# A change to a kernel

A Trainium2 kernel in Tile. Each change is traced through the code before it is run; then its result is given, and at the end why.

## The inputs

The reference program's inputs, by name, type and shape:

~~~text
x: float32 [3125, 64]
src: int32 [100000]
dst: int32 [100000]
edge_attr_128: float32 [100000, 128]
edge_attr_64: float32 [100000, 64]
edge_type_32: int32 [100000]
L0_gnn_relation_weight: float32 [32, 64, 64]
L0_gnn_res_w1: float32 [64, 64]
L0_gnn_res_w2: float32 [64, 64]
L2_gnn_W_f: float32 [256, 64]
L2_gnn_b_f: float32 [64]
L2_gnn_W_s: float32 [256, 64]
L2_gnn_b_s: float32 [64]
L3_gnn_W1l: float32 [64, 320]
L3_gnn_b1l: float32 [320]
L3_gnn_W1r: float32 [64, 320]
L3_gnn_b1r: float32 [320]
L3_gnn_att1: float32 [5, 64]
L3_gnn_bias1: float32 [64]
L3_gnn_W2l: float32 [64, 320]
L3_gnn_b2l: float32 [320]
L3_gnn_W2r: float32 [64, 320]
L3_gnn_b2r: float32 [320]
L3_gnn_att2: float32 [5, 64]
L3_gnn_bias2: float32 [64]
L3_gnn_Wfc: float32 [64, 64]
L3_gnn_bfc: float32 [64]
~~~

## The kernel

This version passes the check below. Parts that the changes do not touch are left out, as marked.

~~~python
from contextlib import ExitStack
from types import SimpleNamespace
import numpy as np
import concourse.bass as bass
import concourse.tile as tile
from concourse import mybir
from concourse.bass import ds
from concourse._compat import with_exitstack
F32 = mybir.dt.float32
I32 = mybir.dt.int32
I16 = mybir.dt.int16
U8 = mybir.dt.uint8
BF = mybir.dt.bfloat16
AF = mybir.ActivationFunctionType
OP = mybir.AluOpType
AX = mybir.AxisListType
ET = mybir.EngineType
PSUM = bass.MemoryType.PSUM
DRAM = bass.MemoryType.DRAM
P = 128
D = 64
R = 32
H = 5
T = 4
EC = T * P
UNROLL = 8
LN_EPS = 1e-5
NEG = -1e30
# ... lines 29 to 35 stand in the diff
MASK = 2.0 ** 100
@with_exitstack
def any_order(ctx: ExitStack, tc: tile.TileContext, a: dict, out: bass.AP):
    nc = tc.nc
    N = out.shape[0]
    NP = a["x"].shape[0]
    NB = NP // P
    NC = a["src"].shape[1]
    NBD = NB + 1
    WJ = -(-(NB * NC + UNROLL) // P)
    NW = WJ * P
    const = ctx.enter_context(tc.tile_pool(name="const", bufs=1))
    dram = ctx.enter_context(tc.tile_pool(name="dram", bufs=1, space=DRAM))
    iota_i = const.tile([P, P], I32)
    nc.gpsimd.iota(iota_i, pattern=[[1, P]], base=0, channel_multiplier=0)
    iota = const.tile([P, P], F32)
    nc.vector.tensor_copy(iota, iota_i)
    pcol_i = const.tile([P, 1], I32)
    nc.gpsimd.iota(pcol_i, pattern=[[0, 1]], base=0, channel_multiplier=1)
    pcol = const.tile([P, 1], F32)
    nc.vector.tensor_copy(pcol, pcol_i)
    ident = const.tile([P, P], F32)
    nc.vector.tensor_scalar(ident, iota, pcol, None, op0=OP.is_equal)
    neg_col = const.tile([P, 1], F32)
    nc.vector.memset(neg_col, NEG)
    bcol = const.tile([P, NBD], F32)
    nc.vector.tensor_scalar(bcol, iota[:, :NBD], float(P), None, op0=OP.mult)
    nc.vector.memset(bcol[:, NB:], -float(P))
    src = const.tile([P, NC, T], I32)
    nc.sync.dma_start(src, a["src"])
    dst = const.tile([P, NC, T], F32)
    wl = const.tile([1, 2, NW], I32)
    total = const.tile([1, 1], I32)
    deg = const.tile([P, NB], F32)
    x = const.tile([P, NB, D], F32)
    nc.sync.dma_start(x, a["x"].rearrange("(b p) d -> p b d", p=P))
    att_pool = ExitStack()
    att_ix = att_pool.enter_context(tc.tile_pool(name="att_ix", bufs=1))
    six = att_ix.tile([P, NC, T], I32)
    dix = att_ix.tile([P, NC, T], I32)
    table0 = dram.tile([R * NP, 2 * D], F32)
    with tc.tile_pool(name="prep", bufs=1) as prep, tc.tile_pool(name="prep_ps", bufs=1, space=PSUM) as pps:
# ... lines 78 to 83 left out
        nc.vector.tensor_scalar(typ_f, typ, float(NP), None, op0=OP.mult)
        nc.vector.tensor_tensor(six, typ_f, src, op=OP.add)
        nc.vector.tensor_tensor(typ_f, typ_f, dst, op=OP.add)
        nc.vector.tensor_scalar(dix, typ_f, 2.0, None, op0=OP.mult)
        HC = NC // 2
        rows_i = prep.tile([HC, 2, EC], I32)
        nc.scalar.dma_start(rows_i, a["dst_rows"].rearrange("(h p) k -> p h k", p=HC))
        rows = prep.tile([HC, 2, EC], F32)
        nc.vector.tensor_copy(rows, rows_i)
        ends = prep.tile([HC, 2, 2], F32)
        nc.vector.tensor_reduce(ends[:, 0, :], rows, AX.X, OP.min)
        nc.vector.tensor_reduce(ends[:, 1, :], rows, AX.X, OP.max)
        eps_ = pps.tile([P, 2, NC], F32)
        for s in range(2):
            for h in range(2):
                nc.tensor.transpose(eps_[:, s, h * HC:(h + 1) * HC], ends[:, s, h:h + 1].to_broadcast([HC, P]),
                                    ident[:HC, :HC])
# ... lines 101 to 103 left out
        nc.vector.tensor_scalar(lo, pcol, float(P), None, op0=OP.mult)
        hi = prep.tile([P, 1], F32)
        nc.vector.tensor_scalar(hi, lo, float(P), None, op0=OP.add)
# ... lines 107 to 141 left out
        step = prep.tile([P, NB], F32)
# ... lines 143 to 150 left out
        wt = prep.tile([P, WJ], F32)
# ... lines 152 to 165 left out
    def item_regs(i, u):
        def load(row, engines, top):
            return nc.values_load(wl[0:1, row, ds(i + u, 1)], engines=engines, min_val=0, max_val=top,
                                  skip_runtime_bounds_check_because="the list is clamped")
# ... lines 170 to 172 left out
    def gather(pool, ix, c, tables, width, tag):
        it = pool.tile([P, T], I32, tag=tag + "_ix")
        nc.gpsimd.tensor_copy(it, ix[:, ds(c, 1), :].rearrange("p o t -> p (o t)"))
        g = pool.tile([P, T, width], F32, tag=tag)
        for t in range(T):
            nc.gpsimd.indirect_dma_start(
                out=g[:, t, :], out_offset=None, in_=tables,
                in_offset=bass.IndirectOffsetOnAxis(ap=it[:, t:t + 1], axis=0))
        return g
# ... lines 182 to 185 left out
        m = work.tile([P, T, P], F32, tag="ends")
# ... lines 187 to 189 left out
    def ends_t_of(work, psum, m, mask):
# ... lines 191 to 197 left out
        neg = work.tile([P, T, P], F32, tag="neg")
        nc.scalar.activation(neg, pt, AF.Identity, bias=neg_col, scale=-NEG)
        return mt, neg
    def new_max(work, psum, logits, h, neg, old, new):
# ... lines 202 to 204 left out
        junk = work.tile([P, T, P], F32, tag="junk", bufs=2)
# ... lines 206 to 230 left out
    def transposed(pool, psum, v):
        vt = pool.tile([D + 1, NP], F32, tag="vt")
        nc.vector.memset(vt[D:D + 1, :], 1.0)
        for b0 in range(0, NB, 4):
            n = min(4, NB - b0)
            pv = psum.tile([D, 4, P], F32, tag="pv", bufs=2)
# ... lines 237 to 240 left out
    with tc.tile_pool(name="t0", bufs=1) as t0, tc.tile_pool(name="t0w", bufs=3) as t0w, \
            tc.tile_pool(name="t0p", bufs=4, space=PSUM) as t0p:
        xt = t0.tile([D, NP], F32)
# ... lines 244 to 247 left out
        for b in range(NB):
            st = t0w.tile([P, R, 2 * D], F32)
# ... lines 250 to 259 left out
    with tc.tile_pool(name="a0", bufs=1) as a0:
# ... lines 261 to 265 left out
        with tc.tile_pool(name="w0", bufs=3) as work, tc.tile_pool(name="p0", bufs=1, space=PSUM) as psum:
            def attention(c, b):
                gs = gather(work, six, c, table0, 2 * D, "gs")
                gd = gather(work, dix, c, halves, D, "gd")
                ef = work.tile([P, T, D], F32)
                nc.sync.dma_start(ef, a["ef64"][ds(c, 1)].rearrange("o p t d -> (o p) t d"))
                m = ends_of(work, c, b)
                mt, neg = ends_t_of(work, psum, m, True)
# ... lines 274 to 276 left out
                att = work.tile([P, T, 1], F32)
# ... lines 278 to 291 left out
                po = psum.tile([P, D + 2], F32)
# ... lines 293 to 299 left out
        with tc.tile_pool(name="n0", bufs=1) as work, tc.tile_pool(name="n0w", bufs=3) as roll, \
                tc.tile_pool(name="np0", bufs=2, space=PSUM) as psum:
# ... lines 302 to 328 left out
    with tc.tile_pool(name="a1", bufs=1) as a1:
# ... lines 330 to 340 left out
        with tc.tile_pool(name="w1", bufs=4) as work, tc.tile_pool(name="p1", bufs=4, space=PSUM) as psum:
            for step_ in range(4):
# ... lines 343 to 345 left out
                def propagate(c, b):
                    g = gather(work, src, c, table1, D, "g")
                    m = ends_of(work, c, b)
                    po = psum.tile([P, D], F32)
# ... lines 350 to 357 left out
        with tc.tile_pool(name="n1", bufs=1) as work:
            nc.vector.tensor_tensor(x, x, y, op=OP.add)
            layernorm(work, x, x)
    with tc.tile_pool(name="a2", bufs=1) as a2:
# ... lines 362 to 372 left out
        with tc.tile_pool(name="n2", bufs=1) as work, tc.tile_pool(name="np2", bufs=2, space=PSUM) as psum:
# ... lines 374 to 382 left out
        with tc.tile_pool(name="w2", bufs=3) as work, tc.tile_pool(name="p2", bufs=2, space=PSUM) as psum:
            def convolve(c, b):
# ... lines 385 to 408 left out
                po = psum.tile([P, D], F32)
# ... lines 410 to 414 left out
        with tc.tile_pool(name="n2b", bufs=1) as work:
# ... lines 416 to 419 left out
    HD = H * D
    K = D + 1
    with tc.tile_pool(name="a3", bufs=1) as a3:
# ... lines 423 to 429 left out
        for layer in (1, 2):
# ... lines 431 to 436 left out
            bias = a3.tile([P, D], F32)
# ... lines 438 to 445 left out
            with tc.tile_pool(name="n3", bufs=1) as work, tc.tile_pool(name="n3w", bufs=3) as roll, \
                    tc.tile_pool(name="np3", bufs=2, space=PSUM) as psum:
                vt = transposed(work, psum, x if layer == 1 else hid)
                for b in range(NB):
# ... lines 450 to 453 left out
                    xl = roll.tile([P, HD], F32)
# ... lines 455 to 463 left out
            with tc.tile_pool(name="w3", bufs=2) as work, tc.tile_pool(name="p3", bufs=1, space=PSUM) as psum:
                def attend(c, b):
                    g = gather(work, src, c, table3, HD, "g")
                    m = ends_of(work, c, b)
                    mt, neg = ends_t_of(work, psum, m, True)
# ... lines 469 to 489 left out
                    po = psum.tile([P, H, K], F32)
# ... lines 491 to 498 left out
            with tc.tile_pool(name="n3b", bufs=1) as work:
# ... lines 500 to 512 left out
        with tc.tile_pool(name="n4", bufs=1) as work, tc.tile_pool(name="np4", bufs=2, space=PSUM) as psum:
# ... lines 514 to 528 left out
class Background:
    def __init__(self, lanes=1, rest=0):
        self.tasks, self.lanes, self.rest = [], lanes, rest
    def add(self, *tasks):
        self.tasks += [[task, 0] for task in tasks]
    def add_next(self, *tasks):
        self.tasks[self.lanes:self.lanes] = [[task, 0] for task in tasks]
    def step(self, n=1):
        for _ in range(n):
            for entry in self.tasks[:self.lanes]:
                if entry[1]:
                    entry[1] -= 1
                    continue
                got = next(entry[0], self)
                if got is self:
                    self.tasks.remove(entry)
                elif got:
                    entry[1] = self.rest
# ... lines 547 to 549 left out
    def step(self, n=1):
        for _ in range(n):
            for stream in self.streams:
                stream.step()
# ... lines 554 to 556 left out
def split(nc, hi, mid, lo, v, r1):
    for _ in split_steps(nc, hi, mid, lo, v, r1):
        pass
# ... lines 560 to 562 left out
    nc.vector.tensor_tensor(r1, v, hi, op=OP.subtract)
# ... lines 564 to 566 left out
    nc.vector.tensor_tensor(lo, r1, mid, op=OP.subtract)
    yield 1
def rsqrt_steps(nc, y, v, t, n_steps=4):
    nc.vector.tensor_scalar(t.bitcast(I32), v.bitcast(I32), 1, None, op0=OP.arith_shift_right)
# ... lines 571 to 588 left out
def in_order(ctx: ExitStack, tc: tile.TileContext, a: dict, out: bass.AP, s0, stop=None):
    nc = tc.nc
    N = out.shape[0]
    NP = a["x"].shape[0]
    NB = NP // P
    NC = a["src"].shape[1]
    NG = NC // G
    E = s0.E
    x, src, rel, pcols, ident, ident_b, high = s0.x, s0.src, s0.rel, s0.pcols, s0.ident, s0.ident_b, s0.high
    const = ctx.enter_context(tc.tile_pool(name="const", bufs=1))
    dram = ctx.enter_context(tc.tile_pool(name="dram", bufs=1, space=DRAM))
    RUNS = some_blocks(NB)
    ones3 = const.tile([P, P], BF)
    nc.vector.memset(ones3, 0.0)
    nc.vector.memset(ones3[:3], 1.0)
    third, fifth = (const.tile([P, 1], F32, name=f"over{k}") for k in (3, 5))
    over_i = const.tile([P, 1], I32)
    for v, k in ((third, 21846.0), (fifth, 13108.0)):
        nc.vector.tensor_scalar(over_i, pcols[:, 0:1], k, None, op0=OP.mult)
        nc.vector.tensor_scalar(over_i, over_i, 16, None, op0=OP.arith_shift_right)
        nc.vector.tensor_copy(v, over_i)
    def window_regs(engines, g):
        _, regs = nc.values_load_multi_w_load_instructions(
            s0.win[0:1, g * G:(g + 1) * G], engines=engines, min_val=0, max_val=N - 1,
            skip_runtime_bounds_check_because="every edge ends in a node")
        return regs
    def gather(out_, table, index, c, t):
        if c * EC + t * P < E:
            nc.gpsimd.indirect_dma_start(out=out_, out_offset=None, in_=table,
                                         in_offset=bass.IndirectOffsetOnAxis(ap=index[:, c, t:t + 1], axis=0))
        else:
            nc.gpsimd.memset(out_, 0)
    def norm_steps(pool, v, b0, b1, o, more=None):
# ... lines 622 to 641 left out
        for i in range(n):
            nc.vector.tensor_scalar(o[:, b0 + i, :], v[:, b0 + i, :], mv[:, i, 0:1], rs[:, 0, i:i + 1],
                                    op0=OP.subtract, op1=OP.mult)
# ... lines 645 to 647 left out
        nc.sync.dma_start(out[:full * P].rearrange("(b p) d -> p b d", p=P), v[:, :full, :])
        if N % P:
            nc.sync.dma_start(out[full * P:], v[:N % P, full, :])
    def rows_of(t, b0, b1):
        return t[b0 * P:b1 * P].rearrange("(b p) d -> p b d", p=P)
    table0, sums0 = s0.table0, s0.sums0
    dinv = const.tile([P, NB], F32)
    dinv2 = const.tile([P, NB], F32)
    steps = ExitStack()
    l1 = steps.enter_context(tc.tile_pool(name="l1", bufs=1))
    parts0 = l1.tile([P, NB, 3, D], BF)
    c8 = l1.tile([P, NB, NP], U8)
    for b in (0, NB - 1):
        nc.vector.memset(c8[:, :, b * P:(b + 1) * P], 0.0)
# ... lines 662 to 762 stand in the diff
            for t in range(T):
                nc.tensor.transpose(pl[:, t, :], grp[g]["rep"][:, t].rearrange("p j n -> p (j n)"), ident)
            grp[g]["pl"] = pl
        def masks(g):
# ... lines 767 to 775 stand in the diff
            s = grp[g]
            res = s["res"]
            pt = work.tile([P, T, P], F32, bufs=1)
            nc.vector.tensor_tensor_reduce(pt.rearrange("p t e -> p (t e)"), s["pl"].rearrange("p t e -> p (t e)"),
                                           s["neg"], 1.0, high, OP.add, OP.min, res[:, D:D + 1])
            nc.scalar.activation(pt, pt, AF.Exp, bias=res[:, D:D + 1], scale=-1.0, accum_out=res[:, D + 1:D + 2])
            s["pt"] = pt
        def turn_back(g):
            pb = psum.tile([P, T, P], F32)
            for t in range(T):
                nc.tensor.transpose(pb[:, t, :], grp[g]["pt"][:, t, :], ident)
            pw = work.tile([P, T, P], F32, bufs=1)
            nc.scalar.activation(pw, pb, AF.Copy)
            grp[g]["pw"] = pw
        def gather_up(g):
# ... lines 791 to 804 stand in the diff
        def finish0(b0, b1):
            n = b1 - b0
            v = bgp.tile([P, 2, 6, SW], F32, name="v")[:, :, :n]
            w = bgp.tile([P, 2, 6], F32, name="w")[:, :, :n]
            d = bgp.tile([P, 2, 6], F32, name="d")[:, :, :n]
            hs = bgp.tile([P, 6, 2, D], F32)
            xb = x[:, b0:b1, :]
            yield from [None] * 8
            for i in range(2):
                nc.scalar.dma_start(v[:, i], rows_of(sums0[i], b0, b1))
            yield from [None] * 8
            nc.vector.tensor_tensor(d[:, 0], v[:, 0, :, D], v[:, 1, :, D], op=OP.min)
            yield
            nc.vector.tensor_tensor(w, d[:, 0:1].to_broadcast([P, 2, n]), v[:, :, :, D], op=OP.subtract)
# ... lines 819 to 829 left out
            nc.vector.tensor_tensor(w, w, d[:, 1:2].to_broadcast([P, 2, n]), op=OP.mult)
            yield
            for i in range(2):
                nc.vector.tensor_tensor(v[:, i, :, :D], v[:, i, :, :D], w[:, i, :, None].to_broadcast([P, n, D]), op=OP.mult)
# ... lines 834 to 840 left out
            for b in range(b0, b1):
                pt = psum.tile([P, P], F32, tag="bg")
                nc.tensor.transpose(pt, hs[:, b - b0].rearrange("p s d -> p (s d)"), ident)
                yield 1
                ht = bgp.tile([P, P], F32)
                nc.scalar.activation(ht, pt, AF.Copy)
                yield 1
                pr = psum.tile([P, 2, D], F32, tag="bg")
                nc.tensor.matmul(pr, ht, res_w, start=True, stop=True)
                yield 1
                q = bgp.tile([P, 2, D], F32)
                nc.scalar.activation(q, pr, AF.Copy, scale=0.01)
# ... lines 853 to 858 left out
            cnt = d[:, 0]
            nc.vector.tensor_tensor(cnt, v[:, 0, :, D + 2], v[:, 1, :, D + 2], op=OP.add)
            yield
            nc.vector.tensor_scalar(d[:, 1], cnt, 1.0, None, op0=OP.max)
            yield
            di = dinv[:, b0:b1]
            yield from norm_steps(bgp, x, b0, b1, x, more=(d[:, 1], di))
            nc.vector.scalar_tensor_tensor(di, cnt, 0.0, di, op0=OP.is_gt, op1=OP.mult)
            yield
            nc.vector.tensor_tensor(dinv2[:, b0:b1], di, di, op=OP.mult)
            yield
            y = hs[:, :n, 0, :]
            nc.vector.tensor_tensor(y, xb, di[:, :, None].to_broadcast([P, n, D]), op=OP.mult)
            yield
# ... lines 873 to 895 stand in the diff
            bg.step()
            if i % 2 == 0 and g >= 0:
                softmax(g)
            bg.step()
            if i + 1 < NPR:
# ... lines 901 to 913 stand in the diff
                turn_back(g)
            if i % 2 and g >= 0:
# ... lines 916 to 921 stand in the diff
        steps.close()
        return
    def loads(pool, name, shape, src_ap, eng=None):
        t = pool.tile(shape, F32, name=name)
        (eng or nc.sync).dma_start(t, src_ap)
        return t
    def weight_steps(room, w2, b3, parts, cols):
        a1, a2, a3, bs = parts
        r1 = room.tile([P, cols], F32, name="r1", tag=f"r1_{cols}")
        lo = room.tile([P, cols], BF, name="lo", tag=f"lo_{cols}")
        yield from split_steps(nc, a1, a2, lo, w2, r1)
        nc.vector.tensor_copy(a3[:D], a1[:D])
        nc.vector.tensor_copy(a3[D:], lo[D:])
        yield
        b_p = [room.tile([3, cols], BF, name=f"b_p{i}", tag=f"b_p{i}_{cols}") for i in range(3)]
        yield from split_steps(nc, *b_p, b3, r1[:3])
        nc.vector.memset(bs, 0.0)
        nc.vector.tensor_scalar(bs[:3], b_p[0], ident[:3, 0:1], None, op0=OP.mult)
        yield
        for i in (1, 2):
            nc.vector.scalar_tensor_tensor(bs[:3], b_p[i], ident[:3, i:i + 1], bs[:3], op0=OP.mult, op1=OP.add)
            yield
    def weight_tiles(pool, cols, name):
        return [pool.tile([P, cols], BF, name=f"{name}{i}") for i in range(4)]
    def stack_steps(psum, vp, i, vt, bufs=1):
        pt = psum.tile([P, 2, P], BF, name="pvt", tag="bg", bufs=bufs)
# ... lines 948 to 950 left out
        nc.scalar.activation(vt, pt, AF.Copy)
        yield 1
    def part_steps(vp, v, r1):
        yield from split_steps(nc, vp[:, :, 0, :], vp[:, :, 1, :], vp[:, :, 2, :], v, r1)
        nc.vector.tensor_copy(vp[:, :, 3, :], vp[:, :, 0, :])
        yield 1
    def product(ps, vt, w):
        nc.tensor.matmul(ps, vt[:, 0, :], w[0], start=True, stop=False)
        nc.tensor.matmul(ps, vt[:, 0, :], w[1], start=False, stop=False)
        nc.tensor.matmul(ps, vt[:, 1, :], w[2], start=False, stop=False)
        nc.tensor.matmul(ps, ones3, w[3], start=False, stop=True)
    D2 = 2 * D
    HD = H * D
    K2 = D + 2
    HC = H * K2
    GW = D + 3 * HC // 2
    HN = H * W
    table2 = dram.tile([NP, D2], F32)
    win2 = dram.tile([NP * 3, D], I32)
    sums2 = [dram.tile([NP, D], F32, name=f"sums2_{i}") for i in range(2)]
    sums3 = [[dram.tile([NP * H, SW], F32, name=f"sums3_{layer}{i}") for i in range(2)] for layer in (1, 2)]
    KEEP = 2
    with tc.tile_pool(name="a1", bufs=1) as a1, tc.tile_pool(name="w1", bufs=3) as work, \
            tc.tile_pool(name="b1", bufs=1) as bgp, tc.tile_pool(name="p1", bufs=1, space=PSUM) as psum, \
# ... lines 975 to 977 left out
        parts = [parts0, a1.tile([P, NB, 3, D], BF, name="parts1")]
        keep = a1.tile([P, KEEP, NB, P], BF)
        wp = weight_tiles(a1, 2 * D2, "cgw")
        bg = Background(2)
# ... lines 982 to 993 left out
        def norm2(b0, b1):
            yield from norm_steps(bgp, x, b0, b1, x)
            vp = bgp.tile([P, 6, 4, D], BF, name="vp", bufs=2)
            r1 = bgp.tile([P, 6, D], F32, name="vr1", bufs=2)
# ... lines 998 to 1028 left out
        def sum_up(k):
            old = parts[k // NB % 2]
            cv = cvs.pop(k)
            ps = psum.tile([P, 3, D], F32, bufs=3)
# ... lines 1033 to 1037 left out
        def after_steps(k):
            step, b = divmod(k, NB)
            ps = pss.pop(k)
# ... lines 1041 to 1051 left out
        def after(k, all_of_it=False):
# ... lines 1053 to 1089 left out
    def weights3(room, layer):
        s = gat[layer - 1]
        att = room.tile([P, H, D], F32, name="att")
# ... lines 1093 to 1125 left out
    def pre3(pool, psum, layer, v, b0, b1):
# ... lines 1127 to 1130 left out
        r1 = pool.tile([P, 6, D], F32, name="vr1")
        yield from part_steps(vp[:, :n], v[:, b0:b1, :], r1[:, :n])
        for i in range(n):
# ... lines 1134 to 1136 left out
            row = pool.tile([P, 3, HC // 2], I32, name="row")
# ... lines 1138 to 1154 left out
    with tc.tile_pool(name="w2", bufs=2) as work, tc.tile_pool(name="b2", bufs=1) as bgp, \
            tc.tile_pool(name="p2", bufs=2, space=PSUM) as psum, ExitStack() as order:
# ... lines 1157 to 1164 left out
        st, grp = {}, {}
        ends, starts = Background(), Background()
        bg = Streams(ends, starts)
        for layer in (1, 2):
            starts.add(weights3(bgp, layer))
        def group(g):
            relr = work.tile([P, G * EC], I16)
# ... lines 1172 to 1176 left out
            nc.vector.tensor_scalar(m3, s["relr"], third, None, op0=OP.is_equal)
# ... lines 1178 to 1181 left out
        def load(c):
            g = c // G
            if c % G == 0:
                group(g)
            et = work.tile([P, T, P], F32, bufs=5)
            nc.sync.dma_start(et, a["ef128T"][:, c, :].rearrange("k (t e) -> k t e", t=T))
            gz = work.tile([P, T, D2], F32, bufs=6)
            for t in range(T):
                gather(gz[:, t, :], table2, src, c, t)
            xw = wins2[c % len(wins2)]
            nc.sync.dma_start(xw[:75], win2[ds(grp[g]["ends"][c % G] * 3, 75)])
            st[c] = dict(et=et, gz=gz, xw=xw)
# ... lines 1194 to 1221 left out
        def gather_up(c):
            g = grp[c // G]
            j = c % G
            if j == 0:
                po = psum.tile([P, D], F32)
                g["po"] = po
            for t in range(T):
                nc.tensor.matmul(g["po"][j * 32:(j + 1) * 32, :], g["m"][:, j, t, :], st[c]["gate"][:, t, :],
                                 start=(t == 0), stop=(t == T - 1))
# ... lines 1231 to 1234 left out
            nc.vector.tensor_copy(res, s["po"])
# ... lines 1236 to 1286 left out
    K = D + 1
# ... lines 1288 to 1293 left out
    def attend(layer):
        s3 = gat[layer - 1]
        v = x if layer == 1 else hid
        with tc.tile_pool(name="w3", bufs=2) as work, tc.tile_pool(name="b3", bufs=1) as bgp, \
                tc.tile_pool(name="p3", bufs=1, space=PSUM) as psum, tc.manual_schedule():
# ... lines 1299 to 1307 left out
            bias = bgp.tile([P, D], F32)
            nc.sync.dma_start(bias, a[f"gat_bias{layer}"].to_broadcast([P, D]))
            st, grp = {}, {}
            ends, starts = Background(rest=3), Background(rest=3)
# ... lines 1312 to 1314 left out
            def group(g):
                relr = work.tile([P, G * EC], I16)
                nc.sync.dma_start(relr, s0.rel_d[g * G:(g + 1) * G].rearrange("(o j) k -> o (j k)", o=1).to_broadcast([P, G * EC]))
                m3 = work.tile([P, G * EC], BF)
                neg = work.tile([P, G * EC], BF)
# ... lines 1320 to 1325 left out
            def load(c):
                if c % G == 0:
                    group(c // G)
                gx = work.tile([P, T, GW], I32, bufs=7)
                for t in range(T):
                    gather(gx[:, t, :], s3.table, src, c, t)
                xw = wins3[c % len(wins3)]
                nc.sync.dma_start(xw[:75], s3.win[ds(grp[c // G]["ends"][c % G] * 3, 75)])
                st[c] = dict(gx=gx, xw=xw)
# ... lines 1335 to 1359 left out
            def spread(c):
                rep = work.tile([P, T, W, H], F32)
# ... lines 1362 to 1366 left out
                    nc.tensor.transpose(pl[:, t, :], st[c]["rep"][:, t].rearrange("p n h -> p (n h)"), ident)
                st[c]["pl"] = pl
            def softmax(c):
                s, j = st[c], c % G
                res = work.tile([HN, SW], F32, bufs=6)
# ... lines 1372 to 1377 left out
            def turn_back(c):
# ... lines 1379 to 1381 left out
                pw = work.tile([P, T, HN], F32)
                nc.scalar.activation(pw, pb, AF.Copy)
                st[c]["pw"] = pw
            def gather_up(c):
                s = st[c]
                po = psum.tile([HN, D], F32, name="po", tag="back")
                gxf = s["gx"].bitcast(F32)
                for t in range(T):
                    nc.tensor.matmul(po, s["pw"][:, t, :], gxf[:, t, :D], start=(t == 0), stop=(t == T - 1))
# ... lines 1391 to 1395 left out
            def finish3(b0, b1):
# ... lines 1397 to 1433 left out
                for i in range(n):
# ... lines 1435 to 1447 left out
                    at = bgp.tile([P, 3, P], F32, name="at")
# ... lines 1449 to 1456 left out
                    po = psum.tile([P, D], F32, name="po3", tag="ends")
# ... lines 1458 to 1472 left out
            def last(b0, b1):
                n = b1 - b0
                vp = bgp.tile([P, RUN3, 4, D], BF, name="vp")
                r1 = bgp.tile([P, RUN3, D], F32, name="vr1")
# ... lines 1477 to 1485 left out
                yield from norm_steps(bgp, x, b0, b1, x)
# ... lines 1487 to 1493 left out
            for i in range(-AHEAD, NC + 3):
                at = lambda off: 0 <= i + off < NC
                if at(AHEAD):
                    load(i + AHEAD)
# ... lines 1498 to 1533 left out
                while runs and i - 2 >= done_after(N, E, runs[0][1]):
                    ends.add(finish3(*runs.pop(0)))
# ... lines 1536 to 1540 left out
            finish(hid)
            return
@with_exitstack
def gnn_stack_kernel(ctx: ExitStack, tc: tile.TileContext, a: dict, out: bass.AP, edges, stop=None):
    nc = tc.nc
    N = out.shape[0]
    NP = a["x"].shape[0]
    NB = NP // P
    NC = a["src"].shape[1]
    HC = NC // 2
    const = ctx.enter_context(tc.tile_pool(name="lists", bufs=1))
    dram = ctx.enter_context(tc.tile_pool(name="lists_d", bufs=1, space=DRAM))
    s = SimpleNamespace(E=edges)
    s.rel_d = dram.tile([NC, EC], I16, name="rel_d")
# ... lines 1555 to 1581 stand in the diff
    nc.vector.memset(s.high, HIGH)
    s.x = const.tile([P, NB, D], F32, name="x")
# ... lines 1584 to 1629 stand in the diff
            t = prep.tile([HC, 2, EC], I32, name=name)
            nc.scalar.dma_start(t, rows.rearrange("(p h) k -> p h k", h=2))
            return t
        r = load("r", a["dst_rows_up"][:NC])
        nxt = load("nxt", a["dst_rows_up"][1:])
        typ = load("typ", a["type_rows"])
        least = prep.tile([HC, 2], F32)
        nc.scalar.dma_start(least, a["least"].rearrange("(p h) -> p h", h=2))
        r0 = r[:, :, 0:1]
        win_i = prep.tile([HC, 2, 1 + T], I32)
        nc.vector.tensor_copy(win_i[:, :, 0:1], r0)
        start = prep.tile([HC, 2, T], F32)
        nc.vector.tensor_scalar(start, r.rearrange("p h (t e) -> p h t e", t=T)[:, :, :, 0], float(NP - 8), None,
                                op0=OP.min)
        nc.vector.tensor_scalar(win_i[:, :, 1:], start, float(R), None, op0=OP.mult)
# ... lines 1645 to 1649 left out
        nc.vector.tensor_tensor(rel, r, r0.to_broadcast([HC, 2, EC]), op=OP.subtract)
        rel_i = prep.tile([HC, 2, EC], I16)
# ... lines 1652 to 1654 left out
        for h in range(2):
            nc.vector.tensor_tensor(trel[:, h].rearrange("p (t e) -> p t e", t=T), r[:, h].rearrange("p (t e) -> p t e", t=T),
                                    start[:, h, :, None].to_broadcast([HC, T, P]), op=OP.subtract)
# ... lines 1658 to 1666 left out
        nc.vector.tensor_scalar(real, r, float(PAD), None, op0=OP.is_lt)
        nc.vector.scalar_tensor_tensor(b2, rel, float(W), real, op0=OP.is_ge, op1=OP.mult)
# ... lines 1669 to 1672 left out
        nc.vector.tensor_scalar(gap, nxt[:, :, 0], float((NB - 1) * P - 1), None, op0=OP.min)
        nc.vector.tensor_tensor(gap, gap, first, op=OP.subtract)
        nc.vector.scalar_tensor_tensor(bad[:, :, 0], gap, float(W - 1), bad[:, :, 0], op0=OP.is_gt, op1=OP.add)
        nc.vector.scalar_tensor_tensor(bad[0:1, 0, 0:1], first[0:1, 0:1], float(P - 1), bad[0:1, 0, 0:1], op0=OP.is_gt, op1=OP.add)
# ... lines 1677 to 1682 left out
        nb_ps = psum.tile([1, 1], F32, tag="ps")
        nc.tensor.matmul(nb_ps, bad_c, ones, start=True, stop=True)
        nc.vector.tensor_scalar(bad_i, nb_ps, 1.0, None, op0=OP.min)
        nc.vector.scalar_tensor_tensor(trel, trel, float(R), typ, op0=OP.mult, op1=OP.add)
        key_i = prep.tile([HC, 2, EC], I16)
# ... lines 1688 to 1699 left out
        nc.vector.scalar_tensor_tensor(s.six, s.src, float(R), etype, op0=OP.mult, op1=OP.add)
# ... lines 1701 to 1706 left out
        nc.vector.scalar_tensor_tensor(s.hi_key, rel_f, float(NB), tmp, op0=OP.mult, op1=OP.add)
# ... lines 1708 to 1717 left out
def lay_out(inputs):
# ... lines 1719 to 1749 left out
    up = np.concatenate([dst, PAD + np.arange((nch + 1) * EC - e, dtype=dst.dtype)])
# ... lines 1751 to 1791 left out
~~~

## The check

Each version is built for the chip and then run in the instruction-level simulator with its race detector on. The run must end, and the outputs must be finite and agree with the reference within bounds. A version can fail by a data race, a semaphore race, a deadlock, NaN or inf, wrong values, a read of memory that it has not written, or a refusal by the build. The simulator fills memory that was never written with NaN and refuses most reads of bytes that still belong to an earlier tile. Tile gives a tile its slot at its first write; tiles of one tag take their slots in the order in which the code first writes them, while other ready work may be reordered; a deadlock over slots is found when the kernel is built.

## Change 1, to the kernel above

~~~diff
--- before.py
+++ after.py
@@ -29,7 +29,6 @@
 BIG = 4096.0
 W = 25
 G = 4
-RW = 2 * D + 32
 SW = D + 4
 PAD = 4096
 HIGH = 1e29
@@ -662,101 +661,97 @@
     with tc.tile_pool(name="w0", bufs=2) as work, tc.tile_pool(name="b0", bufs=1) as bgp, \
             tc.tile_pool(name="p0", bufs=1, space=PSUM) as psum, tc.manual_schedule():
         NPR = NC // 2
-        st, grp = {}, {}
-        bg = Background()
+        st, grp, cnt = {}, {}, {}
+        bg = Background(rest=2)
         res_w = bgp.tile([P, 2, D], F32)
         nc.vector.memset(res_w, 0.0)
         for i in range(2):
             nc.scalar.dma_start(res_w[i * D:(i + 1) * D, i, :], a["res_w"][i * D:(i + 1) * D])
+        p32_far = bgp.tile([P, 1], F32)
+        nc.vector.tensor_scalar(p32_far, pcols[:, 3:4], -MASK, None, op0=OP.mult)
         def load(p):
-            key = work.tile([P, 2 * EC], I16, bufs=3)
+            key = work.tile([P, 2 * EC], I16)
             nc.scalar.dma_start(key, s0.key_d[2 * p:2 * p + 2].rearrange("(o j) k -> o (j k)", o=1).to_broadcast([P, 2 * EC]))
-            ef = work.tile([P, 2, T, D], F32, bufs=3)
+            ef = work.tile([P, 2, T, D], F32)
             nc.scalar.dma_start(ef, a["ef64"][2 * p:2 * p + 2].rearrange("j p t d -> p j t d"))
-            gss, wts = [], []
-            for c in (2 * p, 2 * p + 1):
+            gs = work.tile([P, 2, T, 2 * D], F32, bufs=5)
+            wts = []
+            for jj in range(2):
+                c = 2 * p + jj
                 _, regs = nc.values_load_multi_w_load_instructions(
                     s0.wins[0:1, c, :], engines=[ET.SP], min_val=0, max_val=(NP - 8) * R,
                     skip_runtime_bounds_check_because="the list is clamped")
-                wt = work.tile([P, T, 2, 96], I32, bufs=4)
+                wt = work.tile([P, T, 2, 2 * D], F32, bufs=4)
                 for t in range(T):
-                    nc.sync.dma_start(wt[:, t], table0[ds(regs[t], 2 * P), 0:96].rearrange("(k p) w -> p k w", p=P))
-                gs = work.tile([P, T, RW], I32, bufs=10)
+                    nc.sync.dma_start(wt[:, t], table0[ds(regs[t], 2 * P)].rearrange("(p k) w -> p k w", k=2))
                 for t in range(T):
-                    gather(gs[:, t, :], table0, s0.six, c, t)
-                gss.append(gs)
+                    gather(gs[:, jj, t, :], table0, s0.six, c, t)
                 wts.append(wt)
-            st[p] = dict(key=key, ef=ef, gs=gss, wt=wts)
+            st[p] = dict(key=key, ef=ef, gs=gs, wt=wts)
             if p % 2 == 0:
                 relr = work.tile([P, EC], I16)
                 nc.scalar.dma_start(relr, s0.rel_d[2 * p:2 * p + G, None, :].to_broadcast([G, 32, EC]))
                 att = work.tile([P, T, G], F32)
                 grp[p // 2] = dict(relr=relr, att=att, gs=[])
-            grp[p // 2]["gs"] += gss
+            grp[p // 2]["gs"].append(gs)
         def ends_of(p):
-            oh = work.tile([P, 2, 2 * EC], BF)
-            for k in range(2):
-                nc.vector.tensor_scalar(oh[:, k], st[p]["key"], pcols[:, k:k + 1], None, op0=OP.is_equal)
-            st[p]["oh"] = oh
-        def sources_of(p):
-            st[p]["cnt"] = []
-            for c in (2 * p, 2 * p + 1):
-                lo1 = work.tile([P, T, P], BF)
-                nc.vector.tensor_tensor(lo1, s0.iota_b[:, None, :].to_broadcast([P, T, P]),
-                                        s0.lo_key[:, c, :, None].to_broadcast([P, T, P]), op=OP.is_equal)
-                hi1 = work.tile([P, T, W * NB], BF)
-                for t in range(T):
-                    nc.vector.tensor_scalar(hi1[:, t, :], s0.iota_w, s0.hi_key[:, c, t:t + 1], None, op0=OP.is_equal)
-                st[p]["cnt"].append((lo1, hi1))
+            st[p]["oh"] = []
+            for jj in range(2):
+                oh = work.tile([P, 2, EC], F32, bufs=3)
+                for k in range(2):
+                    nc.vector.tensor_scalar(oh[:, k], st[p]["key"][:, jj * EC:(jj + 1) * EC], pcols[:, 1 + k:2 + k], None,
+                                            op0=OP.is_equal)
+                st[p]["oh"].append(oh)
         def project(p):
             s = st[p]
             gd = psum.tile([P, 2, T, D], F32, bufs=2)
             for jj in range(2):
-                wtb = s["wt"][jj].bitcast(BF)
+                nc.tensor.matmul(gd[:, jj], ident, s["ef"][:, jj], start=True, stop=False)
                 for t in range(T):
                     for k in range(2):
-                        for i in range(3):
-                            nc.tensor.matmul(gd[:, jj, t, :], s["oh"][:, k, jj * EC + t * P:jj * EC + (t + 1) * P],
-                                             wtb[:, t, k, i * D:(i + 1) * D],
-                                             start=(k == 0 and i == 0), stop=(k == 1 and i == 2))
-            tr = psum.tile([P, 2, T, D], F32)
-            for jj in range(2):
-                gsb = s["gs"][jj].bitcast(BF)
-                for i in range(3):
-                    nc.tensor.matmul(tr[:, jj], s0.minus_b, gsb[:, :, i * D:(i + 1) * D], start=(i == 0), stop=(i == 2))
-            s["gd"], s["tr"] = gd, tr
+                        nc.tensor.matmul(gd[:, jj, t, :], s["oh"][jj][:, k, t * P:(t + 1) * P],
+                                         s["wt"][jj][:, t, k, :D], start=False, stop=(t == T - 1 and k == 1))
+            s["gd"] = gd
         def tanh(p):
             s = st[p]
             th = work.tile([P, 2, T, D], F32)
-            nc.vector.tensor_tensor(th, s["gd"], s["ef"], op=OP.add)
-            nc.scalar.activation(th, th, AF.Tanh)
+            nc.scalar.activation(th, s["gd"], AF.Tanh)
             s["th"] = th
         def times(p):
             s = st[p]
-            nc.vector.tensor_tensor(s["th"], s["th"], s["tr"], op=OP.mult)
+            nc.vector.tensor_tensor(s["th"], s["th"], s["gs"][:, :, :, :D], op=OP.mult)
         def sums(p):
             j = p % 2 * 2
             nc.vector.tensor_reduce(grp[p // 2]["att"][:, :, j:j + 2].rearrange("p t j -> p j t"), st[p]["th"], AX.X, OP.add)
-        def count_edges(p, jj):
-            c = 2 * p + jj
-            lo1, hi1 = st[p]["cnt"][jj]
-            if c % G == 0:
-                grp[p // 2]["ends"] = window_regs([ET.DVE, ET.Activation], p // 2)
-            end = grp[p // 2]["ends"][c % G]
-            for h, (n0, n1) in enumerate(((0, 13), (13, W))):
-                pc = psum.tile([P, 13 * NB], F32, bufs=2)
+        def sources_of(c):
+            lo1 = work.tile([P, T, P], BF)
+            hi1 = work.tile([P, T, W * NB], BF)
+            for t in range(T):
+                nc.vector.tensor_scalar(lo1[:, t, :], s0.iota_i, s0.lo_key[:, c, t:t + 1], None, op0=OP.is_equal)
+                nc.vector.tensor_scalar(hi1[:, t, :], s0.iota_w, s0.hi_key[:, c, t:t + 1], None, op0=OP.is_equal)
+            cnt[c] = lo1, hi1
+        def count_edges(c):
+            lo1, hi1 = cnt[c]
+            cnt[c] = []
+            for n0, n1 in ((0, 13), (13, W)):
+                pc = psum.tile([P, 13 * NB], F32, bufs=3)
                 pv = pc[:, :(n1 - n0) * NB]
                 for t in range(T):
                     nc.tensor.matmul(pv, lo1[:, t, :], hi1[:, t, n0 * NB:n1 * NB], start=(t == 0), stop=(t == T - 1))
-                pv = pv.rearrange("p (n s) -> p s n", s=NB)
-                if h == 0:
+                cnt[c].append((n0, n1, pv.rearrange("p (n s) -> p s n", s=NB)))
+        def keep_counts(c):
+            if c % G == 0:
+                grp[c // G]["ends"] = window_regs([ET.DVE, ET.Activation], c // G)
+            end = grp[c // G]["ends"][c % G]
+            for n0, n1, pv in cnt.pop(c):
+                if n0 == 0:
                     c0 = c8[:, :, ds(end, 1)]
                     nc.vector.tensor_tensor(c0, c0, pv[:, :, 0:1], op=OP.add)
                     pv, n0 = pv[:, :, 1:], 1
                 nc.scalar.activation(c8[:, :, n0:][:, :, ds(end, n1 - n0)], pv, AF.Copy)
         def spread(g):
             rep = work.tile([P, T, G, 32], F32, bufs=1)
-            nc.scalar.activation(rep, grp[g]["att"][:, :, :, None].to_broadcast([P, T, G, 32]), AF.Copy)
+            nc.scalar.activation(rep, grp[g]["att"][:, :, :, None].to_broadcast([P, T, G, 32]), AF.Copy, scale=-1.0)
             grp[g]["rep"] = rep
         def turn(g):
             pl = psum.tile([P, T, P], F32)
@@ -767,9 +762,9 @@
             s = grp[g]
             res = work.tile([P, SW], F32)
             neg = work.tile([P, EC], BF, bufs=1)
-            nc.vector.tensor_scalar(neg, s["relr"], pcols[:, 2:3], MASK, op0=OP.not_equal, op1=OP.mult)
+            nc.scalar.activation(neg, s["relr"], AF.Abs, scale=MASK, bias=p32_far)
             junk = work.tile([P, EC], BF, bufs=1)
-            nc.vector.tensor_scalar(junk, s["relr"], pcols[:, 2:3], 0.0, op0=OP.is_equal, op1=OP.add,
+            nc.vector.tensor_scalar(junk, s["relr"], pcols[:, 3:4], 0.0, op0=OP.is_equal, op1=OP.add,
                                     accum_out=res[:, D + 2:D + 3])
             s["res"], s["neg"] = res, neg
         def softmax(g):
@@ -791,14 +786,14 @@
             s = grp[g]
             po = psum.tile([P, D], F32, tag="pl")
             for j in range(G):
-                gf = s["gs"][j].bitcast(F32)
+                gf = s["gs"][j // 2][:, j % 2]
                 for t in range(T):
-                    nc.tensor.matmul(po[j * 32:(j + 1) * 32, :], s["pw"][:, t, j * 32:(j + 1) * 32], gf[:, t, 96:],
+                    nc.tensor.matmul(po[j * 32:(j + 1) * 32, :], s["pw"][:, t, j * 32:(j + 1) * 32], gf[:, t, D:],
                                      start=(t == 0), stop=(t == T - 1))
             s["po"] = po
         def put(g):
             s = grp.pop(g)
-            nc.vector.tensor_copy(s["res"][:, :D], s["po"])
+            nc.scalar.activation(s["res"][:, :D], s["po"], AF.Copy)
             ends = window_regs([ET.SP], g)
             for j in range(G):
                 nc.sync.dma_start(sums0[j % 2][ds(ends[j], W), :D + 3], s["res"][j * 32:j * 32 + W, :D + 3])
@@ -873,23 +868,27 @@
             yield from split_steps(nc, *(parts0[:, b0:b1, i, :] for i in range(3)), y, hs[:, :n, 1, :])
         load(0)
         ends_of(0)
+        sources_of(0)
         load(1)
         runs = list(RUNS)
         for i in range(NPR + 2):
             g = i // 2 - 1
-            if i + 2 < NPR:
-                load(i + 2)
             if i % 2 == 0 and g >= 0:
                 spread(g)
                 masks(g)
-            bg.step(2)
+            bg.step()
             if i < NPR:
-                sources_of(i)
                 project(i)
+                sources_of(2 * i + 1)
+            bg.step()
             if i % 2 == 0 and g >= 0:
                 turn(g)
             if i % 2 and g >= 0:
                 gather_up(g)
+            if i + 2 < NPR:
+                load(i + 2)
+            if i < NPR:
+                count_edges(2 * i)
             bg.step()
             if i < NPR:
                 tanh(i)
@@ -901,13 +900,17 @@
                 ends_of(i + 1)
             bg.step()
             if i < NPR:
-                count_edges(i, 0)
+                keep_counts(2 * i)
                 bg.step()
                 times(i)
                 bg.step()
-                count_edges(i, 1)
+                count_edges(2 * i + 1)
+                if i + 1 < NPR:
+                    sources_of(2 * i + 2)
                 bg.step()
                 sums(i)
+                bg.step()
+                keep_counts(2 * i + 1)
                 st.pop(i)
             bg.step()
             if i % 2 == 0 and g >= 0:
@@ -916,6 +919,7 @@
                 put(g)
                 while runs and (g + 1) * G >= done_after(N, E, runs[0][1]):
                     bg.add(finish0(*runs.pop(0)))
+            bg.step()
         Streams(bg).finish()
     if stop == "L0":
         finish(x)
@@ -1555,27 +1559,26 @@
     s.key_d = dram.tile([NC, EC], I16, name="key_d")
     win_d = dram.tile([NC, 1 + T], I32)
     first_d = dram.tile([NC], F32)
-    s.table0 = dram.tile([NP * R, RW], I32, name="table0")
+    s.table0 = dram.tile([NP * R, 2 * D], F32, name="table0")
     s.sums0 = [dram.tile([NP, SW], F32, name=f"sums0_{i}") for i in range(2)]
     bad_i = const.tile([1, 1], I32)
     pcol_i = const.tile([P, 1], I32)
     nc.gpsimd.iota(pcol_i, pattern=[[0, 1]], base=0, channel_multiplier=1)
     s.iota_i = const.tile([P, P], I16, name="iota_i")
     nc.gpsimd.iota(s.iota_i, pattern=[[1, P]], base=0, channel_multiplier=0)
-    s.pcols = const.tile([P, 3], F32, name="pcols")
+    s.pcols = const.tile([P, 4], F32, name="pcols")
     nc.vector.tensor_copy(s.pcols[:, 0:1], pcol_i)
-    nc.vector.tensor_scalar(s.pcols[:, 1:2], pcol_i, float(P), None, op0=OP.add)
+    nc.vector.tensor_scalar(s.pcols[:, 1:2], pcol_i, 2.0, None, op0=OP.mult)
+    nc.vector.tensor_scalar(s.pcols[:, 2:3], pcol_i, 2.0, 1.0, op0=OP.mult, op1=OP.add)
     p32_i = const.tile([P, 1], I32)
     nc.vector.tensor_scalar(p32_i, pcol_i, 31, None, op0=OP.bitwise_and)
-    nc.vector.tensor_copy(s.pcols[:, 2:3], p32_i)
+    nc.vector.tensor_copy(s.pcols[:, 3:4], p32_i)
     s.ident = const.tile([P, P], F32, name="ident")
     nc.vector.tensor_scalar(s.ident, s.iota_i, s.pcols[:, 0:1], None, op0=OP.is_equal)
     s.ident_b = const.tile([P, P], BF, name="ident_b")
     nc.vector.tensor_scalar(s.ident_b, s.iota_i, s.pcols[:, 0:1], None, op0=OP.is_equal)
     s.minus_b = const.tile([P, P], BF, name="minus_b")
     nc.vector.tensor_scalar(s.minus_b, s.ident, -1.0, None, op0=OP.mult)
-    s.iota_b = const.tile([P, P], BF, name="iota_b")
-    nc.vector.tensor_copy(s.iota_b, s.iota_i)
     s.iota_w = const.tile([P, W * NB], I16, name="iota_w")
     nc.gpsimd.iota(s.iota_w, pattern=[[1, W * NB]], base=0, channel_multiplier=0)
     s.high = const.tile([P, 1], F32, name="high")
@@ -1584,46 +1587,51 @@
     s.src = const.tile([P, NC, T], I32, name="src")
     s.rel = const.tile([P, NC, T], BF, name="rel")
     s.six = const.tile([P, NC, T], I32, name="six")
-    s.lo_key = const.tile([P, NC, T], BF, name="lo_key")
+    s.lo_key = const.tile([P, NC, T], F32, name="lo_key")
     s.hi_key = const.tile([P, NC, T], F32, name="hi_key")
     s.win = const.tile([1, NC], I32, name="win")
     s.wins = const.tile([1, NC, T], I32, name="wins")
     with ExitStack() as es:
         one = es.enter_context(tc.tile_pool(name="t0", bufs=1))
         psum = es.enter_context(tc.tile_pool(name="t0p", bufs=2, space=PSUM))
-        def stacked(src_ap, cols, name, step):
-            parts = [one.tile([P, cols], BF, name=f"{name}{i}") for i in range(3)]
-            with tc.tile_pool(name=name, bufs=2) as room:
-                for c0 in range(0, cols, step):
-                    cs = slice(c0, c0 + step)
-                    v = room.tile([P, step], F32)
-                    nc.sync.dma_start(v, src_ap[:, cs])
-                    r1 = room.tile([P, step], F32)
-                    split(nc, *(q[:, cs] for q in parts), v, r1)
-            return parts
-        wh, wm, wlo = stacked(a["rel_w2"], R * D, "wr", 1024)
-        w3 = one.tile([P, R * D], BF)
-        nc.vector.tensor_copy(w3[:D, :], wh[:D, :])
-        nc.vector.tensor_copy(w3[D:, :], wlo[D:, :])
         nc.scalar.dma_start(s.x, a["x"].rearrange("(b p) d -> p b d", p=P))
-        xh, xm, xl = stacked(a["xT2"], NP, "xt", 640)
-        nc.vector.tensor_copy(xl[D:, :], xh[D:, :])
-        nc.vector.tensor_copy(xh[D:, :], xm[D:, :])
-        rows = es.enter_context(tc.tile_pool(name="t0w", bufs=2))
+        wh, wm, w3 = (one.tile([P, R * D], BF, name=f"w{i}") for i in range(3))
+        with tc.tile_pool(name="tw", bufs=2) as room:
+            for c0 in range(0, R * D, 1024):
+                cs = slice(c0, c0 + 1024)
+                v = room.tile([P, 1024], F32)
+                nc.sync.dma_start(v, a["rel_w2"][:, cs])
+                r1 = room.tile([P, 1024], F32)
+                split(nc, wh[:, cs], wm[:, cs], w3[:, cs], v, r1)
+                nc.vector.tensor_copy(w3[:D, cs], wh[:D, cs])
+        rows = es.enter_context(tc.tile_pool(name="t0w", bufs=3))
+        few = es.enter_context(tc.tile_pool(name="tx", bufs=2))
+        XB = 5
         for b in range(NB):
-            row = rows.tile([P, R, RW], I32)
-            row_b = row.bitcast(BF)
-            nc.vector.tensor_copy(row.bitcast(F32)[:, :, 96:], s.x[:, b, None, :].to_broadcast([P, R, D]))
+            if b % XB == 0:
+                n = min(XB, NB - b) * P
+                v = few.tile([P, XB * P], F32)
+                nc.sync.dma_start(v[:, :n], a["xT2"][:, b * P:b * P + n])
+                xh, xl, xm = (few.tile([P, XB * P], BF, name=f"x{i}") for i in range(3))
+                r1 = few.tile([P, XB * P], F32)
+                up, low = (slice(0, D), slice(0, n)), (slice(D, P), slice(0, n))
+                for part, q in ((up, xh), (low, xl)):
+                    nc.scalar.activation(q[part], v[part], AF.Copy)
+                    nc.vector.tensor_tensor(r1[part], v[part], q[part], op=OP.subtract)
+                nc.scalar.activation(xm[up], r1[up], AF.Copy)
+                nc.scalar.activation(xh[low], r1[low], AF.Copy)
+                nc.vector.tensor_tensor(xl[up], r1[up], xm[up], op=OP.subtract)
+            row = rows.tile([P, R, 2 * D], F32)
+            nc.vector.tensor_copy(row[:, :, D:], s.x[:, b, None, :].to_broadcast([P, R, D]))
             ps = psum.tile([P, R, D], F32)
-            bs = slice(b * P, (b + 1) * P)
+            bs = slice(b % XB * P, (b % XB + 1) * P)
             for c0 in range(0, R * D, 512):
                 cs = slice(c0, c0 + 512)
                 po = ps.rearrange("p r d -> p (r d)")[:, cs]
                 nc.tensor.matmul(po, xh[:, bs], wh[:, cs], start=True, stop=False)
                 nc.tensor.matmul(po, xh[:, bs], wm[:, cs], start=False, stop=False)
                 nc.tensor.matmul(po, xl[:, bs], w3[:, cs], start=False, stop=True)
-            r1 = rows.tile([P, R, D], F32)
-            split(nc, row_b[:, :, 0:D], row_b[:, :, D:2 * D], row_b[:, :, 2 * D:3 * D], ps, r1)
+            nc.scalar.activation(row[:, :, :D], ps, AF.Copy)
             nc.sync.dma_start(s.table0[b * P * R:(b + 1) * P * R].rearrange("(p r) w -> p r w", p=P), row)
         prep = es.enter_context(tc.tile_pool(name="order", bufs=1))
         def load(name, rows):
~~~

### Trace

1. The hunks in order.
- Constants: `RW` goes.
- Layer-0 edge loop: `bg = Background(rest=2)`, new `p32_far`, `key` and `ef` at 2 buffers, `gs` one tile per pair at 5, `wt` as fp32 `[P, T, 2, 2 * D]` at 4.
- `oh` becomes fp32 per chunk at 3 buffers. `tr` goes, `pc` goes from 2 to 3 banks, and `ef` enters `gd` through PE.
- Counting splits into `sources_of`, `count_edges` and `keep_counts`.
- `spread` takes `scale=-1.0`, `neg` comes from ACT `Abs`, and `gather_up` and `put` are adapted.
- The loop moves `load(i + 2)` after `project(i)` and `gather_up(g)`.
- Setup: `table0` is fp32 `2 * D` wide, `pcols` has 4 columns, `iota_b` goes, `lo_key` is F32. Weight and x splitting are rebuilt in pools `tw` and `tx`, and `row` has 3 buffers.

2. Weight split. `split(nc, wh[:, cs], wm[:, cs], w3[:, cs], v, r1)` puts the low part in `w3` on all partitions, then `w3[:D, cs]` is overwritten by `wh[:D, cs]`. The old `w3` was high on top and low below, which is the same content. `R * D` = 2048, so c0 is 0 and 1024, and every column is covered.

3. Does the x split keep its layout? The old code left `xh` = high over middle and `xl` = low over high. In the new code, up: `xh` = bf16(v), `r1` = v − xh, `xm` = bf16(r1), `xl` = r1 − xm, the low part. Low half: `xl` = bf16(v), `r1` = v − xl, and `xh[low]` = bf16(r1), the middle. The layouts agree. `xm[low]` is never written, but only `xm[up]` is read. The operands of each two-input DVE op start on the same partition, 0 or 64.
At b=0 the chunk is n = min(5, NB)·128 columns. At b=4, `bs` is 512 to 640. At b=5 a new chunk starts with `bs` 0 to 128. A short last chunk is read only to its own n, because b stops at NB.

4. Table rows. `ps` is 8 KiB, four banks, twice: all eight banks, as before. Each bank gets `start=True` on its first matmul. ACT copies `ps` into `row[:, :, :D]` and DVE writes `row[:, :, D:]`, so all 128 columns are written before the row DMA. ACT may read PSUM and write SBUF.
Space: `row` is 16 KiB × 3 = 48 KiB, against 20 × 2 + 8 × 2 = 56 KiB. The weights lose 4 KiB. `few` holds (2560 + 2560 + 3 × 1280) × 2, about 17.5 KiB, replacing the three x parts of NP × 2 bytes each. There is no marked growth.

5. Does the wide window match its one-hot? `"(p k) w -> p k w", k=2` places row 2p+k on partition p. `pcols[:, 1:2]` is 2p and `pcols[:, 2:3]` is 2p+1, and `ends_of` uses `1 + k`. The window is 256 rows, 8 nodes × 32 types, and its start is bounded by `(NP - 8) * R`. The match is exact.
The columns of `pcols` have changed meaning. The printed later use is `pcols[:, 0:1]`, which is unchanged. Uses in left-out lines cannot be checked, and the same holds for `iota_b` and `RW`.

6. `gd` in PSUM: 2·4·64·4 = 2048 bytes, one bank. For jj=0, `ident` against `ef` starts over 256 columns, and eight matmuls then accumulate on 64-column pieces. For jj=1 another `start=True` clears the bits of the whole bank. Does that ruin jj=0? The Trainium skill's PSUM page says `first_mm` clears bits and not data, and that only a later non-first matmul into the first group would overwrite. All jj=0 matmuls are issued before, and the page says PSUM writes land in issue order. The first half keeps its sum. Operands are fp32 on both sides throughout.

7. Signs. `tr` used to be the negated projection. Now `times` uses positive `gs[:, :, :, :D]`, and `spread` multiplies by −1. `pl` is therefore still −att, as `softmax` with min and `scale=-1.0` expects. Padding chunks have their `gs` pieces memset to 0, which leaves the product finite.

8. The mask. `Abs(MASK * rel + p32_far)`, with `p32_far` = −MASK · (p & 31) from `pcols[:, 3:4]`. Does equality give exact zero? MASK is 2^100, so both terms are exact in fp32 and cancel exactly. A mismatch gives at least 2^100, about 1.27e30, above `HIGH` = 1e29. An int16 distance tops out near 2^115, inside bf16 range. Empty rows keep the minimum 1e29, and exp(1e29 − 1.27e30) is 0. No inf arises. The input is SBUF int16 with an fp32 `[P, 1]` bias. The Trainium skill's ScalarE page lists abs among the functions found in every table set.

9. Slots under the manual schedule.
- `wt`, 4 slots: `load(2)` in i=0 takes the slots of pair 0, and `project(0)` is written earlier. `ef` is the same.
- `key`, 2 slots: `load(i + 2)` takes key i, last read by `ends_of(i)` one trip earlier.
- `gs`, 5 slots: at i=3, `load(5)` takes pair 0. `gather_up(0)` at i=3 precedes it, and `times(0)` is long past. At i=4, `load(6)` takes pair 1, also read by `gather_up(0)`. At odd i in general pair i−3 is freed in the same trip before the load; at even i, one trip earlier.
- `relr`, 2 slots: `load(4)` at i=2 takes group 0, and `masks(0)` stands at the top of i=2.
- `oh`, 3 slots: `ends_of(i + 1)` needs the slots of tiles 2i−1 and 2i, both read by `project(i)` before.
Each release precedes the need in program order, so no cycle forms here.

10. Counting, first trip: `sources_of(0)` before the loop, then in i=0 `sources_of(1)`, `count_edges(0)`, `keep_counts(0)`, `count_edges(1)`, `sources_of(2)`, `keep_counts(1)`. `lo1`/`hi1` have two slots: `sources_of(2)` takes chunk 0's after `count_edges(0)`, and `sources_of(3)` takes chunk 1's at i=1 after `count_edges(1)`.
`pc` has three slots: `count_edges(1)` writes tiles 2 and 3, and tile 3 takes tile 0's slot, already read by `keep_counts(0)`. At i=1 tiles 4 and 5 take those of 1 and 2, both read. Last trip: the guard `if i + 1 < NPR` stops `sources_of`. The window registers are loaded at even i when c % 4 = 0, before use, and `grp` is popped only in `put` two trips later.

11. Other operands. `lo1` compares int16 `iota_i` with an fp32 scalar from `lo_key`. The lines that fill `lo_key` are left out. `cnt` inside `finish0` is a local name and does not touch the dict. DVE and ACT both read a `pc` bank, and Tile orders same-bank pairs. PSUM banks: `gd` 2, `pc` 3, `pl` 1, `pb` 1, `bg` 1 as printed, 8 in all; the old sum was 2+1+2+1+1+1, also 8.
SBUF in `work`: wt +4, oh +4, gs −5, key −2, ef −2 KiB, net about −1.

12. `put` copies `po` by ACT into `res[:, :D]`; the other columns come from `masks` and `softmax`. `gf = s["gs"][j // 2][:, j % 2]` with append order even, odd gives chunk j, and `gf[:, t, D:]` is x. `rest=2` only spaces out background steps; `step` decrements the count and continues.

13. Weighing: no fault follows from printed lines. The riskiest new access is the shared `gd` bank with two starts, closed by the order of the `jj` loop in `project`. Next is the 5-slot `gs`, closed by `gather_up(g)` standing before `load(i + 2)`. Residual doubt lies in left-out uses of `pcols` and `lo_key`. The forecast is a pass.

Verdict before the run: it passes the check (chance of passing: 80 in 100).

### Result

The version passed the check.

## Why change 1 passed

A near version deadlocked:

~~~text
DeadlockException: Deadlock detected!
Tile gs_1342 (needed by I-1359, InstDMACopy from kernel.py::616) is waiting for a slot of tag 'gs' (without tag= or offset=, a tile's tag is its name) of pool 'w0' (bufs=5); all of that tag's slots are held by gs_1043, gs_1175, gs_765, gs_841, gs_898.
Tile relr_1228 (needed by I-1229, InstDMACopy from kernel.py::693) is waiting for a slot of tag 'relr' (without tag= or offset=, a tile's tag is its name) of pool 'w0' (bufs=2); all of that tag's slots are held by relr_818, relr_951.
[cut]
~~~

From that version to this one:

~~~diff
--- before.py
+++ after.py
@@ -663,5 +663,5 @@
         NPR = NC // 2
         st, grp, cnt = {}, {}, {}
-        bg = Background()
+        bg = Background(rest=2)
         res_w = bgp.tile([P, 2, D], F32)
         nc.vector.memset(res_w, 0.0)
@@ -711,5 +711,5 @@
                     for k in range(2):
                         nc.tensor.matmul(gd[:, jj, t, :], s["oh"][jj][:, k, t * P:(t + 1) * P],
-                                         s["wt"][jj][:, t, k, :D], start=False, stop=(k == 1))
+                                         s["wt"][jj][:, t, k, :D], start=False, stop=(t == T - 1 and k == 1))
             s["gd"] = gd
         def tanh(p):
@@ -874,6 +874,4 @@
         for i in range(NPR + 2):
             g = i // 2 - 1
-            if i + 2 < NPR:
-                load(i + 2)
             if i % 2 == 0 and g >= 0:
                 spread(g)
@@ -888,4 +886,6 @@
             if i % 2 and g >= 0:
                 gather_up(g)
+            if i + 2 < NPR:
+                load(i + 2)
             if i < NPR:
                 count_edges(2 * i)
~~~

The easiest place to break is the position of `load(i + 2)` under `tc.manual_schedule()`. Its tiles take slots that earlier groups still hold.

In the near version `load(i + 2)` stood at the top of the trip. At i=2, `load(4)` wants a third `relr` where two slots exist. Slot one is group 0's, which `masks(0)` reads later in the same trip. The `relr` DMA goes out on `nc.scalar`, and so does `nc.scalar.activation(neg, s["relr"], AF.Abs, ...)`. The DMA therefore likely waits for an instruction behind it on its own engine. At i=3, `load(5)` wants a sixth `gs` where there are five. Pair 0's is freed by `gather_up(0)`, which stood after the load.

The message fits: `relr_1228` waits on `relr_818` and `relr_951`, and `gs_1342` on five held tiles. It is cut and does not name the last readers.

Here `load(i + 2)` follows both `masks(g)` and `gather_up(g)`, so each release stands ahead of the need. The rule is that a tile gets its slot at its first write, in code order within a tag; it comes from the stated check, and the message shows it applied. The near version also differs in `rest=2` and a `stop` flag. The message ties to neither, though no run isolates them.

The shared `gd` bank stays right because all jj=0 matmuls precede the second `start=True`, which clears bits and not data (PSUM page).

On a chip. No chip run of this version is shown, and a pass in the simulator leaves that open.

The trace in hindsight. The forecast was right. Step 9 decided it: it places `gather_up(0)` before `load(5)` at i=3 and `masks(0)` before `load(4)` at i=2, the two tags the near message names.

One false phrase, in step 9: "both read by `project(i)` before". Of tiles 2i−1 and 2i, the first belongs to pair i−1 and is read by `project(i - 1)`; the slot is still free in time. Step 10's "two trips later" holds only from the last use of the registers: for group 0 they are loaded at i=0 and last used at i=1, and `put(0)` pops `grp` at i=3, three trips after the load; nothing turns on it.

Step 13 ranks the `gd` bank above the `gs` slots and leaves out `relr`; the near run shows that slots, those of `relr` among them, were the place that broke. Steps 5 and 11 rested on left-out lines for other `pcols` uses and for the filling of `lo_key`; the pass settles both for this check.

To carry over. When a change cuts a tag's slots or moves a load in a manually scheduled loop, find for each tag the trip where its slots run out, and check that the last reader of the tile being replaced is written before that load, above all when both sit on one engine.
